# A change to a kernel

A Trainium2 kernel in raw Bass. Each change is traced through the code before it is run; then its result is given, and at the end why.

## The inputs

The reference program's inputs, by name, type and shape:

~~~text
x: float32 [16, 128, 512]
ctx_1024: float32 [16, 2048, 512]
L0_xattn_wq: float32 [512, 512]
L0_xattn_bq: float32 [512]
L0_xattn_wk: float32 [512, 512]
L0_xattn_bk: float32 [512]
L0_xattn_wv: float32 [512, 512]
L0_xattn_bv: float32 [512]
L0_xattn_wo: float32 [512, 512]
L0_xattn_bo: float32 [512]
L0_attn_in_proj_w: float32 [2048, 512]
L0_attn_conv_w: float32 [1024, 4]
L0_attn_conv_b: float32 [1024]
L0_attn_x_proj_w: float32 [64, 1024]
L0_attn_dt_proj_w: float32 [1024, 32]
L0_attn_dt_proj_b: float32 [1024]
L0_attn_A_log: float32 [1024, 16]
L0_attn_D: float32 [1024]
L0_attn_out_proj_w: float32 [512, 1024]
L0_attn_mlp_w1: float32 [2048, 512]
L0_attn_mlp_b1: float32 [2048]
L0_attn_mlp_w2: float32 [512, 2048]
L0_attn_mlp_b2: float32 [512]
L0_attn_norm1_w: float32 [512]
L0_ffn_cond: float32 [4, 2048, 256]
L0_ffn_mask: float32 [4, 2048]
L0_ffn_W_shared: float32 [512, 512]
L0_ffn_W_expert: float32 [512, 512]
L0_ffn_W_gate: float32 [512, 7]
L0_ffn_bias: float32 [512]
~~~

## The kernel

This version passes the check below. Parts that the changes do not touch are left out, as marked.

~~~python
from contextlib import ExitStack
import numpy as np
import concourse.bass as bass
from concourse import mybir
F32 = mybir.dt.float32
F32R = mybir.dt.float32r
ALU = mybir.AluOpType
ACT = mybir.ActivationFunctionType
AX = mybir.AxisListType
P = 128
LN_EPS = 1e-5
RMS_EPS = 1e-6
class Chain:
    def __init__(self, eng, sem):
        self.eng, self.sem, self.base, self.n = eng, sem, 0, 0
    def __call__(self, ins):
        self.n += 1
        ins.then_inc(self.sem, 1)
        self.eng.wait_ge(self.sem, self.base + self.n)
    def enter(self, i, per_iteration, before):
        self.base, self.n = i * per_iteration + before, 0
# ... lines 22 to 28 stand in the diff
    blocks = keys // block_keys
    per_block = block_keys // P
    tiles = keys // P
    hd = width // heads
    row_tiles = P // hd
    scale = float(hd) ** -0.5
    queries = P
    assert heads == chunks * row_tiles and per_block == chunks and row_tiles == 4
    QW = chunks * queries
    BANKS = 7
    k_per_batch = blocks * chunks
    max_units = blocks * chunks * 2
    exp_units = tiles * row_tiles
    sum_units = tiles * 2
    PROJ, MAX = 1, 3
    group = 4
    q_steps = batches // group
    T = group * queries
    assert q_steps == 4 and x.shape == (batches, queries, width)
    with ExitStack() as ctx:
# ... lines 49 to 55 stand in the diff
        c_hi = sb("c_hi", [P, 2, chunks, block_keys], F32R)
        c_lo = sb("c_lo", [P, 2, chunks, block_keys], F32R)
        k_hi, k_lo = sb("k_hi", [P, chunks, keys], F32R), sb("k_lo", [P, chunks, keys], F32R)
        v_sb = sb("v_sb", [P, tiles, width])
        probs = sb("probs", [P, 4, 2, QW])
        prob_sums = sb("prob_sums", [P, row_tiles, QW])
        q_raw = sb("q_raw", [P, chunks, queries])
        q_hi, q_lo = sb("q_hi", [P, chunks, queries], F32R), sb("q_lo", [P, chunks, queries], F32R)
# ... lines 64 to 70 stand in the diff
        bk_sb, bv_sb, bq_sb = sb("bk_sb", [P, chunks]), sb("bv_sb", [P, chunks]), sb("bq_sb", [P, chunks])
        eps, minus_half = sb("q_eps", [P, group]), sb("q_minus_half", [P, group])
        wait_taker = sb("q_wait_taker", [P, 1])
# ... lines 74 to 79 stand in the diff
        wq_hi, wq_lo = (k_lo[:, n, :].rearrange("p (k o) -> p k o", o=width) for n in range(2))
        xn_hi = [k_hi[:, par, :].rearrange("p (k t) -> p k t", t=T) for par in range(2)]
# ... lines 82 to 85 left out
        scores = ctx.enter_context(nc.psum_tensor("scores", [P, BANKS, QW], F32))
# ... lines 87 to 90 left out
        o_acc = ctx.enter_context(nc.psum_tensor("o_acc", [P, QW], F32))
# ... lines 92 to 97 left out
        proj_ready = sem("proj_ready")
# ... lines 99 to 102 left out
        summed, pv_done = sem("a_summed"), sem("pv_done")
        den_ready, den_inverted, normalised = sem("den_ready"), sem("den_inverted"), sem("a_normalised")
        assert row_tiles == 4 and tiles % 2 == 0
        attn_ready, attn_stored = sem("attn_ready"), sem("attn_stored")
# ... lines 107 to 111 left out
        product_ready, q_ready = sem("q_product_ready"), sem("q_ready")
# ... lines 113 to 119 stand in the diff
        def block_cols(s):
# ... lines 121 to 123 left out
        def score_bank(t, j):
# ... lines 125 to 132 stand in the diff
            def load_x(i):
# ... lines 134 to 138 left out
            sp.dma_start(wq, wq_t.rearrange("(k p) o -> p k o", p=P)).then_inc(wq_loaded, 16)
            load_x(1)
            for dst, src in ((bq_sb, bq), (bk_sb, bk), (bv_sb, bv)):
                sp.dma_start(dst[:], src).then_inc(bias_loaded, 16)
            sp.dma_start(v_sb[:, 0:chunks, :], wk_t.rearrange("(k p) o -> p k o", p=P)).then_inc(wk_loaded, 16)
            sp.dma_start(v_sb[:, chunks:2 * chunks, :], wv_t.rearrange("(k p) o -> p k o", p=P)
                         ).then_inc(wv_loaded, 16)
            load_x(2)
            sp.dma_start(bo_rows[:], bo.partition_broadcast(P)).then_inc(bo_loaded, 16)
# ... lines 148 to 151 left out
            sp.dma_start(q_raw[:], q_dram[0]).then_inc(q_loaded, 16)
# ... lines 153 to 157 left out
            def batch(i, first, last):
                for s in range(blocks):
                    if s < blocks - 1 or not last:
                        sp.wait_ge(c_lo_ready, i * blocks + s + 1)
                        load(*((i, s + 1) if s < blocks - 1 else (i + 1, 0)))
# ... lines 163 to 165 left out
                    if s == 1 and not first:
                        sp.wait_ge(attn_ready, i * chunks + chunks)
                        sp.dma_start(attn_dram[i - 1], out_sb[:]).then_inc(attn_stored, 16)
                    if s == 2:
                        sp.wait_ge(bo_added, i + 1)
                        sp.dma_start(x_dram[i], x_tile).then_inc(x_stored, 16)
                if not last:
                    sp.wait_ge(x_stored, (i + 1) * 16)
                    sp.dma_start(q_raw[:], q_dram[i + 1]).then_inc(q_loaded, 16)
            batch(0, True, False)
# ... lines 176 to 187 stand in the diff
            pool.wait_ge(ident_ready, 3)
            pool.affine_select(out=ident[:], in_=ident[:], compare_op=ALU.not_equal, fill=1.0, base=0,
                               pattern=[[-1, P]], channel_multiplier=1).then_inc(ident_ready, 1)
            pool.memset(neg_max_pad[:], 0.0).then_inc(ident_ready, 1)
            pool.memset(ones_f[:], 1.0).then_inc(ident_ready, 1)
            def low_part(n, slot):
                pool.wait_ge(c_hi_ready, n + 1)
                pool.tensor_tensor(c_lo[:, slot], c_raw[:], c_hi[:, slot].bitcast(F32),
                                   ALU.subtract).then_inc(c_lo_ready, 1)
            def make_rstd(i):
                pool.wait_ge(moments_ready, i + 1)
                pool.tensor_tensor(rstd[:], moments[:, :, 1], eps[:], ALU.add).then_inc(rstd_ready, 1)
                pool.wait_ge(rstd_ready, i * 2 + 1)
                pool.tensor_tensor(rstd[:], rstd[:], minus_half[:], ALU.pow).then_inc(rstd_ready, 1)
            def add_bo(i):
                pool.wait_ge(x_tile_loaded, (i + 1) * 16)
                pool.tensor_tensor(x_tile, x_tile, bo_rows[:], ALU.add).then_inc(bo_added, 1)
            for i in range(q_steps):
                make_rstd(i)
            low_part(0, 0)
            low_part(1, 1)
            pool.wait_ge(bo_loaded, 16)
            add_bo(0)
            for s in range(2, blocks):
                low_part(s, s % 2)
            with pool.Fori(1, batches) as i:
                low_part(i * blocks, 0)
                low_part(i * blocks + 1, 1)
# ... lines 216 to 223 stand in the diff
                    act.wait_ge(turned, i * group + b + 1)
# ... lines 225 to 241 left out
            def batch(i):
                for s in range(blocks):
                    n = i * blocks + s
                    for g in range(chunks):
                        act.wait_ge(proj_ready, n * 2 * chunks + g + 1)
                        act.activation(k_hi[:, g, block_cols(s)], proj[:, g % 2, :], ACT.Identity,
                                       bias=bk_sb[:, g:g + 1]).then_inc(k_hi_ready, 1)
                    for r in range(per_block):
                        if s == blocks - 1 and r == per_block - 1:
                            break
                        act.wait_ge(proj_ready, n * 2 * chunks + chunks + r + 1)
                        if s == 0 and r == 0:
                            act.wait_ge(pv_done, i * tiles + 2)
                        act.copy(v_sb[:, s * per_block + r, :], value_bank(s, r)).then_inc(v_ready, 1)
                for t in range(tiles):
                    act.wait_ge(scores_ready, i * tiles + t + 1)
                    act.wait_ge(pv_done, i * tiles + t + 1)
# ... lines 259 to 263 left out
                    if t == 0:
                        act.wait_ge(proj_ready, (i + 1) * blocks * 2 * chunks)
# ... lines 266 to 273 stand in the diff
            dve.wait_ge(ident_ready, 6)
            dve.tensor_copy(ident_r[:], ident[:])
            def split_weights(n, loaded, hi, lo):
                dve.wait_ge(loaded, 16)
# ... lines 278 to 284 left out
            def normalise(i):
                dve.wait_ge(x_loaded[i], 16)
                for b in range(group):
                    ins = dve.bn_stats(stats[:, b, :], x_sb[i][:, b, :])
# ... lines 289 to 291 left out
                for b in range(group):
                    ins = dve.bn_aggr(moments[:, b, :], stats[:, b, :])
# ... lines 294 to 297 left out
                for b in range(group):
                    ins = dve.tensor_scalar(xn[:, b, :], x_sb[i][:, b, :], moments[:, b, 0:1],
                                            rstd[:, b:b + 1], ALU.subtract, ALU.mult)
# ... lines 301 to 339 left out
            def divide(i, g):
                n = i * chunks + g
                qs = slice(g * queries, (g + 1) * queries)
                if g == 0:
                    dve.wait_ge(den_ready, i + 1)
                    dve.wait_ge(attn_stored, (i + 1) * 16)
                dve.reciprocal(out_sb[:, g, :], misc[:, qs]).then_inc(den_inverted, 1)
                dve.wait_ge(den_inverted, n + 1)
                dve.tensor_tensor(out_sb[:, g, :], o_acc[:, qs], out_sb[:, g, :], ALU.mult).then_inc(normalised, 1)
                dve.wait_ge(normalised, n + 1)
                dve.tensor_tensor(out_sb[:, g, :], out_sb[:, g, :], bv_sb[:, g:g + 1].to_broadcast([P, queries]),
                                  ALU.add).then_inc(attn_ready, 1)
# ... lines 352 to 360 left out
            def batch(i, first, last):
                split_queries(i)
                for s in range(blocks):
                    n = i * blocks + s
                    low_keys(n, s, 0)
                    low_keys(n, s, 1)
                    if s == 0 and not first:
                        divide(i - 1, 0)
                    for g in range(chunks):
                        if g + 2 < chunks:
                            low_keys(n, s, g + 2)
                        if g == 2 and (s < blocks - 1 or not last):
                            if s > 0 or not first:
                                dve.wait_ge(proj_ready, n * 2 * chunks)
                            high_part(n + 1, (s + 1) % 2)
                        reduce_max(i, s, g)
                    if s == 0 and not first:
                        for g in range(1, chunks):
                            divide(i - 1, g)
# ... lines 380 to 386 left out
            batch(0, True, False)
# ... lines 388 to 397 stand in the diff
                pe.wait_ge(xn_ready, i + 1)
# ... lines 399 to 431 left out
            def project(out, products, part=None):
# ... lines 433 to 438 left out
                if end == len(steps):
                    ins.then_inc(proj_ready, 1)
            def project_k(i, s, g, first):
                n, slot = i * blocks + s, s % 2
# ... lines 443 to 456 left out
            def project_v(i, s, r, part=None):
                n, slot = i * blocks + s, s % 2
                pe.wait_ge(weights_split, 2)
                if s == blocks - 1 and r == per_block - 1:
                    if part == 0:
                        pe.wait_ge(attn_ready, (i + 1) * chunks)
# ... lines 463 to 471 left out
            def score_for_max(i, s, g, first):
# ... lines 473 to 476 left out
                pe.wait_ge(k_hi_ready, (i * blocks + s) * chunks + g + 1)
# ... lines 478 to 513 left out
            def values(i, t):
                if t == 0:
                    pe.wait_ge(v_ready, (i + 1) * k_per_batch + chunks)
                pe.wait_ge(exp_done, i * exp_units + row_tiles * (t + 1))
                for g in range(chunks):
                    for j in range(row_tiles):
                        h = g * row_tiles + j
                        ins = pe.matmul(o_acc[head_rows(j), g * queries:(g + 1) * queries],
                                        v_sb[:, t, h * hd:(h + 1) * hd],
                                        probs[:, (2 * t + j // 2) % 4, j % 2, g * queries:(g + 1) * queries],
                                        start=(t == 0 and g == 0), stop=(t == tiles - 1),
                                        skip_group_check=True, tile_position=(0, j * hd))
                ins.then_inc(pv_done, 1)
            def sum_over_keys(i):
                pe.wait_ge(summed, (i + 1) * sum_units + 4)
                for j in range(row_tiles):
                    ins = pe.matmul(misc[head_rows(j), :], ones_f[:], prob_sums[:, j, :],
                                    start=True, stop=True, tile_position=(0, j * hd))
                ins.then_inc(den_ready, 1)
            def enter(i, first):
                project_k(i, 0, 0, first)
                if not first:
                    values(i - 1, tiles - 1)
                project_k(i, 0, 1, first)
                if not first:
                    sum_over_keys(i - 1)
                project_k(i, 0, 2, first)
            def batch(i, first, last):
                for s in range(blocks):
# ... lines 543 to 552 left out
                    if s < blocks - 1:
                        project_v(i, s, 3)
                turn_neg_max(i)
                project_v(i, blocks - 1, 3, 0)
                score_tile(i, 0)
                project_v(i, blocks - 1, 3, 1)
                for t in range(1, tiles):
                    score_tile(i, t)
                    values(i, t - 1)
                if not last:
                    enter(i + 1, False)
            enter(0, True)
            batch(0, True, False)
# ... lines 566 to 575 stand in the diff
    rank = w_dt_t.shape[0]
    states = a_log.shape[2]
    chunks, inner_chunks = width // P, inner // P
    group = 2
    steps = batches // group
    T = group * seq
    pairs = inner_chunks // 2
    SG = 2
    groups = states // SG
    units = groups * pairs
    rows = rank + 2 * states
    half = inner_chunks // 2
    LAST_PAIR_AT = units - groups
    assert seq == P and inner_chunks == 2 * chunks == 8 and rows == 64 and pairs == 4 and taps == 4
    assert steps % 2 == 0 and rank % 32 == 0
# ... lines 591 to 602 left out
    with ExitStack() as ctx:
        def sb(name, shape, dt=F32):
            return ctx.enter_context(nc.sbuf_tensor(name, shape, dt))
# ... lines 606 to 622 stand in the diff
        xn_t = sb("b_xn_t", [P, chunks, T])
# ... lines 624 to 652 stand in the diff
        xn_ready, turned, xn_t_ready = sem("b_xn_ready"), sem("b_turned_ready"), sem("b_xn_t_ready")
        x_product, tap_ready, x_taken = sem("b_x_product"), sem("b_tap_ready"), sem("b_x_taken")
# ... lines 655 to 672 left out
                                                  sem("b_zm_stored"))
# ... lines 674 to 680 stand in the diff
            return tokens.rearrange("p (b t) -> p b t", t=seq)
# ... lines 682 to 687 left out
        def run_steps(eng, front, body, finish):
            front(0, 0)
            body(0, 0, True, False)
            for i in range(1, steps - 1):
# ... lines 692 to 699 stand in the diff
            sp.dma_start(x1[:], x_v[0]).then_inc(x_loaded, 16)
            w_in_v = w_in_t.rearrange("(k p) o -> p k o", p=P)
            for part in range(2):
                cols = slice(part * inner, (part + 1) * inner)
                sp.dma_start(w_in[:, :, cols], w_in_v[:, :, cols]).then_inc((x_half_loaded, z_half_loaded)[part], 16)
                if part == 0:
                    sp.dma_start(conv_w_sb[:], conv_w).then_inc(x_half_loaded, 16)
# ... lines 707 to 716 stand in the diff
            def store_bc(j):
                sp.wait_ge(dbc_ready, j + 1)
                sp.dma_start(bc_dram[j], bc_rows[rank:rows, :]).then_inc(bc_stored, 16)
                sp.wait_ge(bc_stored, (j + 1) * 16)
            def load_bc(j, g):
                for which in range(2):
                    row = which * states + g * SG
                    sp.dma_start(bc[:, g, which], bc_dram[j, row:row + SG, :].partition_broadcast(P)
# ... lines 725 to 751 left out
            def finish():
                sp.wait_ge(zm_ready, steps)
                sp.dma_start(zm_v[steps - 1], mix[:]).then_inc(zm_stored, 16)
# ... lines 755 to 763 stand in the diff
                               pattern=[[-1, P]], channel_multiplier=1).then_inc(ready, 1)
            pool.memset(eps_ln[:], LN_EPS).then_inc(ready, 1)
            pool.memset(eps_rms[:], RMS_EPS).then_inc(ready, 1)
            pool.memset(zeros[:], 0.0).then_inc(ready, 1)
            pool.memset(minus_half[:], -0.5).then_inc(ready, 1)
            pool.wait_ge(ready, 6)
            pool.memset(dt_low[rank:rank + 1, :], 1.0).then_inc(ready, 1)
            pool.wait_ge(ready, 7)
            def make_rstd(n, out, variance, eps, done):
                pool.tensor_tensor(out[:], variance, eps[:], ALU.add).then_inc(done, 1)
                pool.wait_ge(done, n * 2 + 1)
                pool.tensor_tensor(out[:], out[:], minus_half[:], ALU.pow).then_inc(done, 1)
            def norm_rstd(j):
                pool.wait_ge(moments_ready, (j + 1) * group)
                make_rstd(j, rstd, moments[:, :, 1], eps_ln, rstd_ready)
                pool.wait_ge(rstd_ready, (j + 1) * 2)
                pool.tensor_tensor(shift_ln[:], moments[:, :, 0], rstd[:], ALU.mult).then_inc(shift_ready, 1)
# ... lines 781 to 786 stand in the diff
                                   ALU.mult).then_inc(weighted, 1)
# ... lines 788 to 800 left out
                                   ALU.mult).then_inc(dt_u_ready, 1)
# ... lines 802 to 807 stand in the diff
            def body(i, par, first, last):
                j = i + 1
                for m in range(units):
# ... lines 811 to 816 left out
                    pool.tensor_tensor(
                        drive[:, m % 4], dt_u[:, 2 * p:2 * p + 2, :].unsqueeze(1).to_broadcast([P, SG, 2, T]),
                        bc[:, g, 0].unsqueeze(2).to_broadcast([P, SG, 2, T]), ALU.mult
# ... lines 820 to 830 left out
                    if not last:
# ... lines 832 to 835 left out
                        if m == POOL_DT_H0:
# ... lines 837 to 844 stand in the diff
                    act.wait_ge(sum_ready, t * group + b + 1)
                    act.activation(squares, mix[:, b, :], ACT.Square, scale=float(width) ** -0.5,
                                   accum_out=mean_sq[:, b:b + 1]).then_inc(squared, 1)
                    act.wait_ge(squared, t * group + b + 1)
            def scale_out(t):
                act.wait_ge(weighted, t + 1)
                for b in range(group):
                    ins = act.activation(mix[:, b, :], mix[:, b, :], ACT.Copy, scale=out_rstd[:, b:b + 1])
                ins.then_inc(zm_ready, 1)
            def layernorm(j, par):
# ... lines 855 to 857 left out
                for b in range(group):
                    ins = act.activation(xn[:, par, b, :], x1[:, b, :], ACT.Identity, bias=shift_ln[:, b:b + 1],
                                         scale=rstd[:, b:b + 1])
# ... lines 861 to 866 left out
            def tap(j, par, n):
                act.wait_ge(x_product, j * pairs + n + 1)
# ... lines 869 to 886 left out
            def take_dbc(j, first):
# ... lines 888 to 891 left out
                act.copy(bc_rows[rank:rows, :], work[rank:rows, 0, 0:T]).then_inc(dbc_ready, 1)
# ... lines 893 to 912 left out
            def front(j, par):
                layernorm(j, par)
                take_turned(j)
                act.wait_ge(x_half_loaded, X_HALF_LOADED)
                for n in range(pairs):
                    tap(j, par, n)
                act.wait_ge(loaded, LOADED)
                act.activation(a_neg[:], a_neg[:], ACT.Exp).then_inc(a_ready, 1)
# ... lines 921 to 931 left out
            def body(i, par, first, last):
                j = i + 1
                for m in range(units):
# ... lines 935 to 938 left out
                    slot = decay[:, m % 2].rearrange("p (q t) -> p q t", t=seq)
                    act.copy(slot[:, :, 0], zeros[:])
                    for s in range(SG):
                        for cc in range(2):
                            c, q = 2 * p + cc, (s * 2 + cc) * group
                            ins = act.activation(slot[:, q:q + group, 1:], by_batch(dt[:, par, c, :])[:, :, 1:], ACT.Exp,
                                                 scale=a_neg[:, c, g * SG + s:g * SG + s + 1])
# ... lines 946 to 980 left out
            def finish():
                take_squares(steps - 1)
# ... lines 983 to 990 stand in the diff
            dve.wait_ge(ready, 7)
            def add_heads(j, b, bank):
# ... lines 993 to 997 left out
                chain(dve.bn_stats(stats[:, b, :], x1[:, b, :]))
                dve.memset(wait_taker[:], 0.0)
                dve.bn_aggr(moments[:, b, :], stats[:, b, :]).then_inc(moments_ready, 1)
# ... lines 1001 to 1037 left out
                    dve.tensor_tensor(mix[:, b, :], work[:, b, :], xn[:, par, b, :], ALU.add).then_inc(sum_ready, 1)
            def front(j, par):
# ... lines 1040 to 1045 stand in the diff
                dve.wait_ge(a_ready, 1)
                dve.tensor_scalar(a_neg[:], a_neg[:], -1.0, None, ALU.mult).then_inc(a_ready, 1)
# ... lines 1048 to 1051 left out
            def body(i, par, first, last):
                j = i + 1
                chain.base, chain.n = (i + 1) * FRONT_LINKS, 0
                for m in range(units):
# ... lines 1056 to 1058 left out
                    dve.tensor_tensor_scan(decay[:, m % 2], decay[:, m % 2],
                                           drive[:, m % 4].rearrange("p n c t -> p (n c t)"),
# ... lines 1061 to 1069 left out
                    dve.tensor_tensor(drive[:, m % 4],
                                      decay[:, m % 2].rearrange("p (n c t) -> p n c t", c=2, t=T),
                                      bc[:, g, 1].unsqueeze(2).to_broadcast([P, SG, 2, T]),
# ... lines 1073 to 1083 left out
            def finish():
# ... lines 1085 to 1092 stand in the diff
            def project_heads(j, b, first):
# ... lines 1094 to 1116 left out
            def project_in_x(j, n):
# ... lines 1118 to 1123 left out
                ins.then_inc(x_product, 1)
# ... lines 1125 to 1133 left out
            def project_x(j, par):
                pe.wait_ge(u_ready, j + 1)
                for c in range(inner_chunks):
                    ins = pe.matmul(work[0:rows, 0, 0:T], w_x[:, c], u[:, par, c, :],
                                    start=(c == 0), stop=(c == inner_chunks - 1))
                ins.then_inc(dbc_product, 1)
            def project_dt(j, h):
# ... lines 1141 to 1145 left out
                for c in range(half):
                    col = (h * half + c) * P
                    ins = pe.matmul(work[:, c // 2, (c % 2) * T:(c % 2 + 1) * T], w_dt[:, col:col + P],
                                    dt_low[:], start=True, stop=True)
                ins.then_inc(dt_product, 1)
# ... lines 1151 to 1156 stand in the diff
                        ins = pe.matmul(work[:, b, :], gate[:, par, c, b * P:(b + 1) * P], w_out[:, c, :],
                                        start=(c == 0), stop=(c == inner_chunks - 1))
                    if p == pairs - 1:
                        ins.then_inc(out_ready, 1)
# ... lines 1161 to 1166 stand in the diff
                    project_in_x(j, n)
                pe.wait_ge(z_half_loaded, Z_HALF_LOADED)
                for cc in range(2):
                    project_in_z(j, 0, cc)
                pe.wait_ge(loaded, LOADED)
# ... lines 1172 to 1174 left out
                for n in range(1, pairs):
# ... lines 1176 to 1181 stand in the diff
                    p, g = m // groups, m % groups
                    if g == 0:
                        pe.wait_ge(y_ready, i * pairs + p + 1)
                        for cc in range(2):
                            c = 2 * p + cc
                            pe.matmul(y_ps[:, cc * T:(cc + 1) * T], d_diag[:, c], u[:, par, c, :],
                                      start=(cc == 0), stop=False, skip_group_check=True)
                    pe.wait_ge(y_part, i * units + m + 1 + 2)
                    for s in range(SG):
                        ins = pe.matmul(y_ps[:], ident[:], drive[:, m % 4, s].rearrange("p c t -> p (c t)"),
                                        start=False, stop=(g == groups - 1 and s == SG - 1), skip_group_check=True)
# ... lines 1193 to 1209 left out
                        project_out(i, par, PE_OUT.index(m), last)
# ... lines 1211 to 1216 stand in the diff
    gates = w_gate.shape[1]
    chunks, hidden_chunks = width // P, hidden // P
    group = 2
    steps = batches // group
    T = group * P
# ... lines 1222 to 1229 left out
    with ExitStack() as ctx:
        def sb(name, shape, dt=F32):
            return ctx.enter_context(nc.sbuf_tensor(name, shape, dt))
        def psum(name, shape):
            return ctx.enter_context(nc.psum_tensor(name, shape, F32))
        def sem(name):
            return ctx.enter_context(nc.semaphore(name))
        w1_hi, w1_lo = sb("c_w1_hi", [P, chunks, hidden], F32R), sb("c_w1_lo", [P, chunks, hidden], F32R)
        w2_hi, w2_lo = sb("c_w2_hi", [P, hidden_chunks, width], F32R), sb("c_w2_lo", [P, hidden_chunks, width], F32R)
        w_s, w_e = sb("c_w_s", [P, chunks, width]), sb("c_w_e", [P, chunks, width])
        w_g = sb("c_w_g", [P, chunks, gates])
        b1_sb = sb("c_b1", [P, hidden_chunks])
        b2_sb, norm_sb, bias_sb = sb("c_b2", [P, width]), sb("c_norm", [P, width]), sb("c_bias", [P, width])
        ident = sb("c_ident", [P, P])
        eps_ln, eps_rms = sb("c_eps_ln", [P, group]), sb("c_eps_rms", [P, group])
        minus_half = sb("c_minus_half", [P, group])
        wait_taker = sb("c_wait_taker", [P, 1])
        zm = sb("c_zm", [P, 2, group, width])
        x1 = sb("c_x1", [P, group, width])
# ... lines 1249 to 1251 left out
        mix = sb("c_mix", [P, group, width])
        xf = sb("c_xf", [P, group, width])
        out_sb = xf
        squares, mean_sq = sb("c_squares", [P, width]), sb("c_mean_sq", [P, group])
        rms_rstd, rstd = sb("c_rms_rstd", [P, group]), sb("c_rstd", [P, group])
        stats, moments = sb("c_stats", [P, group, 6]), sb("c_moments", [P, group, 2])
# ... lines 1258 to 1286 left out
        block = ctx.enter_context(nc.Block())
# ... lines 1288 to 1294 left out
        def _(sp):
            sp.sem_inc(out_stored, 16)
            w1_v = w1_t.rearrange("(k p) o -> p k o", p=P)
            w2_v = w2_t.rearrange("(m p) o -> p m o", p=P)
            sp.dma_start(zm[:, 0], zm_v[0]).then_inc(zm_loaded, 16)
            for n in range(pieces):
                if n >= 2:
                    sp.wait_ge(w1_split, n - 1)
                sp.dma_start(w1_raw[n % 2], w1_v[:, :, n * piece * P:(n + 1) * piece * P]
                             ).then_inc(w1_loaded[n % 2], 16)
                if n >= 2:
                    sp.wait_ge(w2_split, n - 1)
                sp.dma_start(w2_raw[n % 2], w2_v[:, n * piece:(n + 1) * piece, :]).then_inc(w2_loaded[n % 2], 16)
                if n == 1:
                    for dst, src in ((b1_sb[:], b1), (b2_sb[:], b2.partition_broadcast(P)),
                                     (norm_sb[:], norm_w.partition_broadcast(P)),
                                     (bias_sb[:], bias.partition_broadcast(P))):
                        sp.dma_start(dst, src).then_inc(consts_loaded, 16)
            sp.wait_ge(w2_split, pieces)
            sp.dma_start(x1[:], x1_v[0]).then_inc(x1_loaded, 16)
            sp.wait_ge(zm_loaded, 16)
            sp.dma_start(zm[:, 1], zm_v[1]).then_inc(zm_loaded, 16)
            for dst, src in ((w_g[:], w_gate.rearrange("(k p) o -> p k o", p=P)),
                             (w_s[:], w_shared_t.rearrange("(k p) o -> p k o", p=P)),
                             (w_e[:], w_expert_t.rearrange("(k p) o -> p k o", p=P))):
                sp.dma_start(dst, src).then_inc(experts_loaded, 16)
            def body(i, par, first, last):
                if first:
                    return
                if not last:
                    sp.wait_ge(mix_ready, i * group + group)
                    sp.dma_start(zm[:, 1 - par], zm_v[i + 1]).then_inc(zm_loaded, 16)
                sp.wait_ge(x2_ready, i)
                sp.dma_start(x1[:], x1_v[i]).then_inc(x1_loaded, 16)
                sp.wait_ge(ffn_taken, i * group + 1)
                sp.dma_start(out_v[i - 1], out_sb[:]).then_inc(out_stored, 16)
            run_steps(sp, body)
            sp.wait_ge(ffn_taken, steps * group + 1)
            sp.dma_start(out_v[steps - 1], out_sb[:]).then_inc(out_stored, 16)
            sp.wait_ge(out_stored, 16 * (steps + 1))
        CONSTS_LOADED, EXPERTS_LOADED = 4 * 16, 3 * 16
        @block.gpsimd
        def _(pool):
            pool.memset(ident[:], 0.0).then_inc(ready, 1)
            pool.memset(eps_ln[:], LN_EPS).then_inc(ready, 1)
            pool.memset(eps_rms[:], RMS_EPS).then_inc(ready, 1)
            pool.memset(minus_half[:], -0.5).then_inc(ready, 1)
            pool.memset(logits[:], LOWEST).then_inc(ready, 1)
            pool.wait_ge(ready, 5)
            pool.affine_select(out=ident[:], in_=ident[:], compare_op=ALU.not_equal, fill=1.0, base=0,
                               pattern=[[-1, P]], channel_multiplier=1).then_inc(ready, 1)
            for n in range(pieces):
                rows = slice(n * piece, (n + 1) * piece)
                pool.wait_ge(w2_high, n + 1)
                pool.tensor_tensor(w2_lo[:, rows, :], w2_raw[n % 2], w2_hi[:, rows, :].bitcast(F32),
                                   ALU.subtract).then_inc(w2_split, 1)
            def make_rstd(n, out, variance, eps, done):
                pool.tensor_tensor(out[:], variance, eps[:], ALU.add).then_inc(done, 1)
                pool.wait_ge(done, n * 2 + 1)
                pool.tensor_tensor(out[:], out[:], minus_half[:], ALU.pow).then_inc(done, 1)
            def body(t, par, first, last):
                pool.wait_ge(consts_loaded, CONSTS_LOADED)
                pool.wait_ge(zm_turned, (t + 1) * group)
                pool.tensor_tensor(zm[:, par], zm[:, par], b2_sb[:].unsqueeze(1).to_broadcast([P, group, width]),
                                   ALU.add).then_inc(zm_biased, 1)
                pool.wait_ge(squared, (t + 1) * group)
                make_rstd(t, rms_rstd, mean_sq[:], eps_rms, rms_ready)
                pool.wait_ge(moments_ready, t + 1)
                make_rstd(t, rstd, moments[:, :, 1], eps_ln, rstd_ready)
            run_steps(pool, body)
        @block.scalar
        def _(act):
# ... lines 1367 to 1372 left out
            def take_squares(t):
                for b in range(group):
                    act.wait_ge(mix_ready, t * group + b + 1 + group)
                    act.activation(squares[:], mix[:, b, :], ACT.Square, scale=float(width) ** -0.5,
                                   accum_out=mean_sq[:, b:b + 1]).then_inc(squared, 1)
# ... lines 1378 to 1412 left out
        def _(dve):
# ... lines 1414 to 1538 left out
        def _(pe):
# ... lines 1540 to 1622 left out
def perceiver_layer(nc, i, out):
    batches, seq, width = i["x"].shape
    heads_shape = (batches, P, width // P, seq)
    q_dram = nc.dram_tensor("q_scratch", heads_shape, F32).ap()
    x_dram = nc.dram_tensor("x_scratch", (batches, seq, width), F32).ap()
# ... lines 1628 to 1638 stand in the diff
    import concourse.bacc as bacc
# ... lines 1640 to 1644 left out
    laid_out = {
        "x": a["x"],
        "ctx": a["ctx_1024"].transpose(0, 2, 1),
        "xattn_wq": a["xattn_wq"].T, "xattn_wk": a["xattn_wk"].T, "xattn_wv": a["xattn_wv"].T,
        "xattn_wo": a["xattn_wo"].T,
        "xattn_bq": by_channel(a["xattn_bq"]), "xattn_bk": by_channel(a["xattn_bk"]),
        "xattn_bv": by_channel(a["xattn_bv"]), "xattn_bo": a["xattn_bo"],
        "in_proj_w": a["in_proj_w"].T, "conv_w": by_channel(a["conv_w"]), "conv_b": by_channel(a["conv_b"]),
        "x_proj_w": a["x_proj_w"].T, "dt_proj_w": a["dt_proj_w"].T, "dt_proj_b": a["dt_proj_b"][None, :],
        "A_log": by_channel(a["A_log"]), "D": by_channel(a["D"]), "out_proj_w": a["out_proj_w"].T,
        "norm1_w": a["norm1_w"], "mlp_w1": a["mlp_w1"].T, "mlp_b1": by_channel(a["mlp_b1"]),
# ... lines 1656 to 1667 left out
~~~

## The check

Each version is built for the chip and then run in the instruction-level simulator with its race detector on. The run must end, and the outputs must be finite and agree with the reference within bounds. A version can fail by a data race, a semaphore race, a deadlock, NaN or inf, wrong values, a read of memory that it has not written, or a refusal by the build. The simulator fills memory that was never written with NaN and refuses most reads of bytes that still belong to an earlier tile.

## Change 1, to the kernel above

~~~diff
--- before.py
+++ after.py
@@ -22,7 +22,7 @@
     def leave(self, per_iteration, iterations, before):
         assert self.n == per_iteration, (self.n, per_iteration)
         self.base, self.n = 0, before + per_iteration * iterations
-def cross_attention(nc, x, wq_t, bq, ctx_t, wk_t, wv_t, bk, bv, bo, q_dram, attn_dram, x_dram, heads):
+def cross_attention(nc, x, wq_t, bq, ctx_t, wk_t, wv_t, bk, bv, bo, q_dram, attn_dram, x_dram, heads, semaphores):
     batches, width, keys = ctx_t.shape
     chunks = width // P
     block_keys = 512
@@ -49,7 +49,7 @@
         def sb(name, shape, dt=F32):
             return ctx.enter_context(nc.sbuf_tensor(name, shape, dt))
         def sem(name):
-            return ctx.enter_context(nc.semaphore(name))
+            return semaphores.enter_context(nc.semaphore(name))
         wk_hi, wk_lo = sb("wk_hi", [P, chunks, width], F32R), sb("wk_lo", [P, chunks, width], F32R)
         wv_hi, wv_lo = sb("wv_hi", [P, chunks, width], F32R), sb("wv_lo", [P, chunks, width], F32R)
         c_raw = sb("c_raw", [P, chunks, block_keys])
@@ -64,7 +64,6 @@
         max_parts = sb("max_parts", [P, chunks, row_tiles, blocks])
         neg_max_pad = sb("neg_max_pad", [P, chunks * row_tiles, hd])
         neg_max = sb("neg_max", [P, QW], F32R)
-        out_sb = sb("attn_out_sb", [P, chunks, queries])
         ident = sb("a_ident", [P, P])
         ident_r = sb("ident_r", [P, P], F32R)
         ones_f = sb("ones_f", [P, hd])
@@ -74,6 +73,7 @@
         stats, moments = sb("q_stats", [P, group, 6]), sb("q_moments", [P, group, 2])
         rstd = sb("q_rstd", [P, group])
         bo_rows = sb("bo_rows", [P, width])
+        out_sb = sb("attn_out_sb", [P, chunks, queries])
         x_tile = q_raw[:].rearrange("p g t -> p (g t)")
         wq = v_sb[:, 2 * chunks:3 * chunks, :]
         q_out = v_sb[:, 3 * chunks:4 * chunks, :].rearrange("p b (g t) -> p b g t", t=queries)
@@ -113,7 +113,6 @@
         q_stored = sem("q_stored")
         bo_loaded, x_tile_loaded = sem("a_bo_loaded"), sem("a_x_tile_loaded")
         bo_added, x_stored = sem("a_bo_added"), sem("a_x_stored")
-        block = ctx.enter_context(nc.Block())
         ctx_v = ctx_t.rearrange("b (k p) s -> b p k s", p=P)
         x_v = x.rearrange("(s b) t d -> s t b d", b=group)
         q_v = q_dram.rearrange("(s b) p g t -> s p b g t", b=group)
@@ -125,8 +124,7 @@
             return scores[:, (row_tiles * t + j) % BANKS, :]
         def value_bank(s, r):
             return o_acc[:] if s == blocks - 1 and r == per_block - 1 else proj[:, r % 2, :]
-        @block.sync
-        def _(sp):
+        def run_sync(sp):
             sp.sem_inc(attn_stored, 16)
             def load(b, s):
                 sp.dma_start(c_raw[:], ctx_v[b, :, :, block_cols(s)]).then_inc(ctx_loaded, 16)
@@ -176,12 +174,15 @@
             with sp.Fori(1, batches - 1) as i:
                 batch(i, False, False)
             batch(batches - 1, False, True)
-            sp.wait_ge(attn_ready, (batches + 1) * chunks)
-            sp.dma_start(attn_dram[batches - 1], out_sb[:]).then_inc(attn_stored, 16)
-            sp.wait_ge(attn_stored, 16 * (batches + 1))
+            sp.wait_ge(proj_ready, batches * blocks * 2 * chunks)
+            sp.wait_ge(attn_stored, 16 * batches)
             sp.wait_ge(x_stored, 16 * batches)
-        @block.gpsimd
-        def _(pool):
+            def store_last():
+                sp.wait_ge(attn_ready, (batches + 1) * chunks)
+                sp.dma_start(attn_dram[batches - 1], out_sb[:]).then_inc(attn_stored, 16)
+                sp.wait_ge(attn_stored, 16 * (batches + 1))
+            return store_last
+        def run_gpsimd(pool):
             pool.memset(ident[:], 0.0).then_inc(ident_ready, 1)
             pool.memset(eps[:], LN_EPS).then_inc(ident_ready, 1)
             pool.memset(minus_half[:], -0.5).then_inc(ident_ready, 1)
@@ -216,8 +217,8 @@
                 add_bo(i)
                 for s in range(2, blocks):
                     low_part(i * blocks + s, s % 2)
-        @block.scalar
-        def _(act):
+            pool.wait_ge(proj_ready, batches * blocks * 2 * chunks)
+        def run_scalar(act):
             act.sem_inc(v_ready, chunks)
             def high_queries(i):
                 for b in range(group):
@@ -266,8 +267,7 @@
                         act.copy(v_sb[:, tiles - 1, :], value_bank(blocks - 1, per_block - 1)).then_inc(v_ready, 1)
             with act.Fori(0, batches) as i:
                 batch(i)
-        @block.vector
-        def _(dve):
+        def run_vector(dve):
             dve.sem_inc(max_taken, 2)
             dve.sem_inc(summed, 4)
             dve.sem_inc(attn_ready, chunks)
@@ -388,10 +388,11 @@
             with dve.Fori(1, batches - 1) as i:
                 batch(i, False, False)
             batch(batches - 1, False, True)
-            for g in range(chunks):
-                divide(batches - 1, g)
-        @block.tensor
-        def _(pe):
+            def divide_last():
+                for g in range(chunks):
+                    divide(batches - 1, g)
+            return divide_last
+        def run_tensor(pe):
             pe.sem_inc(pv_done, 2)
             pe.wait_ge(ident_ready, 6)
             def turn_queries(i):
@@ -566,10 +567,15 @@
             with pe.Fori(1, batches - 1) as i:
                 batch(i, False, False)
             batch(batches - 1, False, True)
-            values(batches - 1, tiles - 1)
-            sum_over_keys(batches - 1)
+            def values_last():
+                values(batches - 1, tiles - 1)
+                sum_over_keys(batches - 1)
+            def attention_done(eng):
+                eng.wait_ge(attn_ready, (batches + 1) * chunks)
+            return values_last, attention_done
+        return run_sync, run_gpsimd, run_scalar, run_vector, run_tensor
 def mamba(nc, x, attn_dram, wo_t, w_in_t, conv_w, conv_b, w_x_t, w_dt_t, dt_b, a_log, d_skip,
-          w_out_t, norm_w, x1_dram, zm_dram):
+          w_out_t, norm_w, x1_dram, zm_dram, semaphores):
     batches, seq, width = x.shape
     inner = w_out_t.shape[0]
     taps = conv_w.shape[2]
@@ -606,17 +612,22 @@
         def psum(name, shape):
             return ctx.enter_context(nc.psum_tensor(name, shape, F32))
         def sem(name):
-            return ctx.enter_context(nc.semaphore(name))
+            return semaphores.enter_context(nc.semaphore(name))
         wo = sb("b_wo", [P, chunks, width])
         w_in = sb("b_w_in", [P, chunks, 2 * inner])
         w_x = sb("b_w_x", [P, inner_chunks, rows])
         w_dt = sb("b_w_dt", [rank + 1, inner])
-        w_out = sb("b_w_out", [P, inner_chunks, width])
-        norm_sb = sb("b_norm", [P, width])
         conv_w_sb, conv_b_sb = sb("b_conv_w", [P, inner_chunks, taps]), sb("b_conv_b", [P, inner_chunks])
         a_neg, d_sb = sb("b_a", [P, inner_chunks, states]), sb("b_d", [P, inner_chunks])
         ident = sb("b_ident", [P, P])
-        d_diag = sb("b_d_diag", [P, inner_chunks, P])
+        zeros = sb("b_zeros", [P, SG * 2 * group])
+        stats, moments = sb("b_stats", [P, group, 6]), sb("b_moments", [P, group, 2])
+        eps_ln, eps_rms = sb("b_eps_ln", [P, group]), sb("b_eps_rms", [P, group])
+        minus_half = sb("b_minus_half", [P, group])
+        wait_taker = sb("b_wait_taker", [P, 1])
+        shift_ln = sb("b_shift_ln", [P, group])
+        rstd, out_rstd, mean_sq = sb("b_rstd", [P, group]), sb("b_out_rstd", [P, group]), sb("b_mean_sq", [P, group])
+        dt_low = sb("b_dt_low", [rank + 1, T])
         attn = sb("b_attn", [P, group, chunks, P])
         x1 = sb("b_x1", [P, group, width])
         xn = sb("b_xn", [P, 2, group, width])
@@ -624,29 +635,24 @@
         u = sb("b_u", [P, 2, inner_chunks, T])
         gate = sb("b_gate", [P, 2, inner_chunks, T])
         bc_rows = sb("b_bc_rows", [rows, T])
-        dt_low = sb("b_dt_low", [rank + 1, T])
         dt = sb("b_dt", [P, 2, inner_chunks, T])
         dt_u = sb("b_dt_u", [P, inner_chunks, T])
         bc = sb("b_bc", [P, groups, 2, SG, T])
+        drive = sb("b_drive", [P, 4, SG, 2, T])
         mix = sb("b_mix", [P, group, width])
         spare = sb("b_spare", [P, group * width])
-        zeros = sb("b_zeros", [P, SG * 2 * group])
-        drive = sb("b_drive", [P, 4, SG, 2, T])
-        stats, moments = sb("b_stats", [P, group, 6]), sb("b_moments", [P, group, 2])
-        eps_ln, eps_rms = sb("b_eps_ln", [P, group]), sb("b_eps_rms", [P, group])
-        minus_half = sb("b_minus_half", [P, group])
-        wait_taker = sb("b_wait_taker", [P, 1])
-        shift_ln = sb("b_shift_ln", [P, group])
-        rstd, out_rstd, mean_sq = sb("b_rstd", [P, group]), sb("b_out_rstd", [P, group]), sb("b_mean_sq", [P, group])
+        d_diag = sb("b_d_diag", [P, inner_chunks, P])
+        w_out = sb("b_w_out", [P, inner_chunks, width])
+        norm_sb = sb("b_norm", [P, width])
         e_neg = (x1[:].rearrange("p b d -> p (b d)"), mix[:].rearrange("p b d -> p (b d)"))
         e_round = (attn[:].rearrange("p b g t -> p (b g t)"), spare[:])
         squares = spare[:, 0:width]
-        decay = psum("b_decay", [P, 2, SG * 2 * T])
         y_ps = psum("b_y", [P, 512])
         work = psum("b_work", [P, 3, 512])
+        decay = psum("b_decay", [P, 2, SG * 2 * T])
         ready = sem("b_ready")
         a_ready, diag_ready = sem("b_a_ready"), sem("b_diag_ready")
-        wo_loaded, loaded = sem("b_wo_loaded"), sem("b_loaded")
+        wo_loaded, loaded, out_loaded = sem("b_wo_loaded"), sem("b_loaded"), sem("b_out_loaded")
         x_half_loaded, z_half_loaded = sem("b_x_half_loaded"), sem("b_z_half_loaded")
         attn_loaded, x_loaded = sem("b_attn_loaded"), sem("b_x_loaded")
         o_ready, x1_ready, x1_stored = sem("b_o_ready"), sem("b_x1_ready"), sem("b_x1_stored")
@@ -674,7 +680,6 @@
         moments_ready, rstd_ready, out_rstd_ready = sem("b_moments_ready"), sem("b_rstd_ready"), sem("b_out_rstd")
         shift_ready = sem("b_shift_ready")
         dve_order = sem("b_dve_order")
-        block = ctx.enter_context(nc.Block())
         attn_v = attn_dram.rearrange("(s b) p g t -> s p b g t", b=group)
         x_v, x1_v, zm_v = (t.rearrange("(s b) t d -> s t b d", b=group) for t in (x, x1_dram, zm_dram))
         def by_batch(tokens):
@@ -692,8 +697,7 @@
                 body(i, i % 2, False, False)
             body(steps - 1, 1, False, True)
             finish()
-        @block.sync
-        def _(sp):
+        def run_sync(sp, store_last):
             sp.sem_inc(zm_stored, 32)
             sp.dma_start(attn[:], attn_v[0]).then_inc(attn_loaded, 16)
             sp.dma_start(wo[:], wo_t.rearrange("(k p) o -> p k o", p=P)).then_inc(wo_loaded, 16)
@@ -707,10 +711,11 @@
                     sp.dma_start(conv_b_sb[:], conv_b).then_inc(x_half_loaded, 16)
             for dst, src in ((w_x[:], w_x_t.rearrange("(k p) o -> p k o", p=P)),
                              (w_dt[0:rank, :], w_dt_t), (w_dt[rank:rank + 1, :], dt_b),
-                             (a_neg[:], a_log), (d_sb[:], d_skip),
-                             (norm_sb[:], norm_w.partition_broadcast(P)),
-                             (w_out[:], w_out_t.rearrange("(k p) o -> p k o", p=P))):
+                             (a_neg[:], a_log), (d_sb[:], d_skip)):
                 sp.dma_start(dst, src).then_inc(loaded, 16)
+            store_last()
+            sp.dma_start(norm_sb[:], norm_w.partition_broadcast(P)).then_inc(out_loaded, 16)
+            sp.dma_start(w_out[:], w_out_t.rearrange("(k p) o -> p k o", p=P)).then_inc(out_loaded, 16)
             def store_x1(j):
                 sp.wait_ge(xn_ready, j + 1)
                 sp.dma_start(x1_v[j], x1[:]).then_inc(x1_stored, 16)
@@ -755,9 +760,8 @@
                 sp.wait_ge(x1_stored, 16 * steps)
                 sp.wait_ge(zm_stored, 16 * (steps + 2))
             run_steps(sp, front, body, finish)
-        X_HALF_LOADED, Z_HALF_LOADED, LOADED = 3 * 16, 16, 7 * 16
-        @block.gpsimd
-        def _(pool):
+        X_HALF_LOADED, Z_HALF_LOADED, LOADED, OUT_LOADED = 3 * 16, 16, 5 * 16, 2 * 16
+        def run_gpsimd(pool):
             pool.memset(ident[:], 0.0).then_inc(ready, 1)
             pool.wait_ge(ready, 1)
             pool.affine_select(out=ident[:], in_=ident[:], compare_op=ALU.not_equal, fill=1.0, base=0,
@@ -781,6 +785,7 @@
                 pool.wait_ge(shift_ready, j * 2 + 1)
                 pool.tensor_tensor(shift_ln[:], zeros[:, 0:group], shift_ln[:], ALU.subtract).then_inc(shift_ready, 1)
             def weigh_out(t):
+                pool.wait_ge(out_loaded, OUT_LOADED)
                 pool.wait_ge(squared, (t + 1) * group)
                 make_rstd(t, out_rstd, mean_sq[:], eps_rms, out_rstd_ready)
                 pool.tensor_tensor(mix[:], mix[:], norm_sb[:].unsqueeze(1).to_broadcast([P, group, width]),
@@ -802,6 +807,7 @@
             def front(j, par):
                 norm_rstd(j)
                 pool.wait_ge(loaded, LOADED)
+                pool.wait_ge(x_product, 1)
                 pool.tensor_tensor(d_diag[:], ident[:].unsqueeze(1).to_broadcast([P, inner_chunks, P]),
                                    d_sb[:].unsqueeze(2).to_broadcast([P, inner_chunks, P]),
                                    ALU.mult).then_inc(diag_ready, 1)
@@ -837,8 +843,7 @@
                             make_dt(j, 1 - par, 0)
                             make_dt_u(j, 1 - par, 0)
             run_steps(pool, front, body, lambda: weigh_out(steps - 1))
-        @block.scalar
-        def _(act):
+        def run_scalar(act):
             act.wait_ge(ready, 7)
             def take_squares(t):
                 for b in range(group):
@@ -983,8 +988,7 @@
                 scale_out(steps - 1)
             run_steps(act, front, body, finish)
         FRONT_LINKS = group + pairs * (taps - 2)
-        @block.vector
-        def _(dve):
+        def run_vector(dve, divide_last):
             chain = Chain(dve, dve_order)
             dve.sem_inc(y_part, 2)
             dve.sem_inc(y_ready, 1)
@@ -1040,6 +1044,7 @@
                 chain.base, chain.n = 0, 0
                 for b in range(group):
                     add_heads(j, b, 2 - b)
+                divide_last()
                 dve.wait_ge(x_half_loaded, X_HALF_LOADED)
                 for n in range(pairs):
                     convolve(j, par, n)
@@ -1085,8 +1090,7 @@
                 end_pair(steps - 1, 1, pairs - 1)
                 add_input(steps - 1, 1, True)
             run_steps(dve, front, body, finish)
-        @block.tensor
-        def _(pe):
+        def run_tensor(pe, values_last, attention_done):
             pe.sem_inc(summed, 4)
             pe.wait_ge(ready, 7)
             pe.wait_ge(wo_loaded, 16)
@@ -1151,6 +1155,7 @@
             def project_out(i, par, p, last):
                 pe.wait_ge(y_ready, i * pairs + p + 2)
                 if p == 0:
+                    pe.wait_ge(out_loaded, OUT_LOADED)
                     pe.wait_ge(t_taken, (i + (1 if last else 2)) * 2)
                 for b in range(group):
                     for c in (2 * p, 2 * p + 1):
@@ -1161,6 +1166,7 @@
             def front(j, par):
                 for b in range(group):
                     project_heads(j, b, True)
+                values_last()
                 turn(j, par)
                 pe.wait_ge(x_half_loaded, X_HALF_LOADED)
                 for n in range(pairs):
@@ -1176,6 +1182,7 @@
                     for cc in range(2):
                         project_in_z(j, n, cc)
                 pe.wait_ge(diag_ready, 1)
+                attention_done(pe)
             def body(i, par, first, last):
                 j = i + 1
                 for m in range(units):
@@ -1211,6 +1218,7 @@
             def finish():
                 project_out(steps - 1, 1, pairs - 1, True)
             run_steps(pe, front, body, finish)
+        return run_sync, run_gpsimd, run_scalar, run_vector, run_tensor
 def feed_forward(nc, x1_dram, zm_dram, w1_t, b1, w2_t, b2, norm_w, w_gate, w_shared_t, w_expert_t, bias, out):
     batches, _, width = x1_dram.shape
     hidden = w2_t.shape[0]
@@ -1628,11 +1636,34 @@
     attn_dram = nc.dram_tensor("attn_scratch", heads_shape, F32).ap()
     x1_dram = nc.dram_tensor("x1_scratch", (batches, seq, width), F32).ap()
     zm_dram = nc.dram_tensor("zm_scratch", (batches, seq, width), F32).ap()
-    cross_attention(nc, i["x"], i["xattn_wq"], i["xattn_bq"], i["ctx"], i["xattn_wk"], i["xattn_wv"], i["xattn_bk"],
-                    i["xattn_bv"], i["xattn_bo"], q_dram, attn_dram, x_dram, heads=16)
-    mamba(nc, x_dram, attn_dram, i["xattn_wo"], i["in_proj_w"], i["conv_w"], i["conv_b"],
-          i["x_proj_w"], i["dt_proj_w"], i["dt_proj_b"], i["A_log"], i["D"], i["out_proj_w"], i["norm1_w"],
-          x1_dram, zm_dram)
+    with ExitStack() as semaphores:
+        attention = cross_attention(nc, i["x"], i["xattn_wq"], i["xattn_bq"], i["ctx"], i["xattn_wk"], i["xattn_wv"],
+                                    i["xattn_bk"], i["xattn_bv"], i["xattn_bo"], q_dram, attn_dram, x_dram, 16,
+                                    semaphores)
+        state_space = mamba(nc, x_dram, attn_dram, i["xattn_wo"], i["in_proj_w"], i["conv_w"], i["conv_b"],
+                            i["x_proj_w"], i["dt_proj_w"], i["dt_proj_b"], i["A_log"], i["D"], i["out_proj_w"],
+                            i["norm1_w"], x1_dram, zm_dram, semaphores)
+        block = semaphores.enter_context(nc.Block())
+        @block.sync
+        def _(sp):
+            store_last = attention[0](sp)
+            state_space[0](sp, store_last)
+        @block.gpsimd
+        def _(pool):
+            attention[1](pool)
+            state_space[1](pool)
+        @block.scalar
+        def _(act):
+            attention[2](act)
+            state_space[2](act)
+        @block.vector
+        def _(dve):
+            divide_last = attention[3](dve)
+            state_space[3](dve, divide_last)
+        @block.tensor
+        def _(pe):
+            values_last, attention_done = attention[4](pe)
+            state_space[4](pe, values_last, attention_done)
     feed_forward(nc, x1_dram, zm_dram, i["mlp_w1"], i["mlp_b1"], i["mlp_w2"], i["mlp_b2"], i["norm1_w"],
                  i["W_gate"], i["W_shared"], i["W_expert"], i["bias"], out)
 def kernel(**inputs):
~~~

### Trace

1. Diff, in order.
 - `cross_attention` takes `semaphores`, and `sem` enters that stack.
 - `out_sb` is allocated last, after `bo_rows`.
 - The attention block is gone, and its five bodies become `run_*` functions.
 - SP's tail waits on `proj_ready`, `attn_stored` and `x_stored`, then returns `store_last`.
 - Pool's tail waits on `proj_ready`.
 - Vector returns `divide_last`; PE returns `values_last` and `attention_done`.
 - `mamba` gets the same stack, a new SBUF order, and PSUM order `y_ps`, `work`, `decay`.
 - `out_loaded` is new, `LOADED` is 5*16 and `OUT_LOADED` is 2*16. `norm_sb` and `w_out` load after `store_last()`.
 - Pool waits on `out_loaded` in `weigh_out` and on `x_product` before `d_diag`.
 - Vector runs `divide_last()` after `add_heads`. PE runs `values_last()` after `project_heads`, waits on `out_loaded` at p == 0, and calls `attention_done(pe)` at the end of its front.
 - `perceiver_layer` builds one Block for both phases.

2. Constants. `assert q_steps == 4` gives 16 batches. The `xn_hi` view needs keys = chunks*512, so keys = 2048, blocks = 4, tiles = 16, width = 512. In mamba T = 256, inner = 1024, rank = 32, states = 16, groups = 8, units = 32, steps = 8.

3. The attention `ExitStack` closes at its return, so mamba tensors take the same addresses while both run in one Block. Attention bytes per partition, without padding: wk/wv 0-32768, c_raw to 40960, c_hi to 57344, c_lo to 73728, k_hi to 106496, k_lo to 139264, v_sb to 172032, probs to 188416, prob_sums to 196608, q_raw/q_hi/q_lo to 202752, max_parts/neg_max_pad/neg_max to 207104, ident/ident_r/ones_f to 208256, small tensors including bv_sb to 208484, bo_rows to 210532, out_sb to 212580. The limit is about 208 KiB. The move of `out_sb` adds no byte, and about 250 remain before padding. Alignment padding is not visible here, but the same set of tensors was already placed.

4. Mamba bytes: wo to 8192, w_in to 40960, w_x to 43008, w_dt to 47104, conv/a/d to 47808, ident to 48320, small tensors to about 48476, dt_low to 49500, attn to 53596, x1 to 57692, xn to 65884, xn_t to 69980, u to 86364, gate to 102748, bc_rows to 103772, dt to 120156, dt_u to 128348, bc to 161116, drive to 177500, mix to 181596, spare to 185692, d_diag to 189788, w_out to 206172, norm_sb to 208220. All of it lies below out_sb.

5. Do SP's first loads and Pool's memsets hit live attention data? They cover 0-57692: wk/wv, c_raw, c_hi and the start of c_lo. SP and Pool both first wait `proj_ready >= batches * blocks * 2 * chunks` = 16*32 = 512. The last increment comes from `project_v(15, 3, 3, 1)`, the last reader of weights and context. MATMULs complete in program order, so every projection read is finished. The splitting reads of c_raw and c_hi on Pool and Vector fed those projections. Score tiles 1 to 15 still read k_hi/k_lo, from 73728 up, outside these writes.

6. Scalar and Vector begin mamba with `wait_ge(ready, 7)`, and `ready` follows Pool's wait, so the small tensors, x1, xn and xn_t (47808-69980) are written only over c_hi/c_lo.

7. DRAM. Mamba reads x_dram after SP's `x_stored` 256 for 16 stores. For attn_dram, `attn_stored` starts at 16 and batches 0 to 14 add 240: 256 = 16*batches. `attn_v[0]` needs batches 0 and 1. Batch 15 belongs to `attn_v[7]`; `store_last` issues its store on SP and waits for 272 before SP proceeds to any later attn load. A full count means landed data even where stores share the semaphore.

8. What stays live for the deferred tail? `values(15, 15)` reads v_sb tile 15 at 169984-172032 (drive slot 2) and probs slots (30+j//2)%4 = 2 and 3 at 180224-188416 (mix, spare, d_diag). `sum_over_keys` reads prob_sums (d_diag, w_out) and ones_f (norm_sb).
 - d_diag: Pool has `pool.wait_ge(x_product, 1)`. That increment sits on a matmul issued after `values_last()`, and MATMULs finish in order. Both tail readers are done.
 - w_out and norm_sb: issued after `store_last()`, whose wait is attn_ready 17*4 = 68, which needs `den_ready`.
 - drive, mix and spare: their writers use dt or the output path, fed by products later than `values_last()`. The exact front lines of `make_dt` are left out.
 - u, gate, dt and bc over k_hi/k_lo/v_sb: likewise fed by `x_product` or later, so after all score matmuls.

9. PSUM. Attention: scores banks 0-6, o_acc bank 7. Mamba: y_ps 0, work 1-3, decay 4-7. Score banks for t = 15 are 60..63 mod 7 = 4, 5, 6, 0; for t = 14 they are 0, 1, 2, 3. Can `project_heads` write work while Scalar still reads a score? Before leaving attention, PE runs `values(i, 14)`, which waits for exp_done through tile 14, so banks 1-3 are free; tile 15 uses none of them. The suspicion closes on that wait.

10. Where is `misc`? Its line is left out. In the old flow `enter` writes proj right after values(14) with tile 15 pending, so proj fits only in banks 1-3; two-slot maxima units fit four others, which suggests misc in bank 0. That is y_ps, first written in PE's body after `attention_done(pe)` waits for attn_ready 68. An inference, not a printed line.

11. Bank 7 (`o_acc`) against decay: Scalar writes decay in its body from `dt`. dt needs project_dt, project_x and `u_ready`, and u comes from Vector's `convolve`, queued behind `divide_last()`. `divide` waits on its own `normalised` product, itself past the o_acc read, so the read is complete. Front stages recur in the body while decay and y are busy, which points to work banks for them.

12. Deadlock? PE: project_heads needs wo, attn and ready, all issued before `store_last`. Then values_last needs exp_done (Scalar's finished loop) and `summed` 16*32+4 from the attention loops. Vector: add_heads needs o_ready and x1, then `divide_last` needs den_ready 16 and attn_stored 256, already reached. SP's store_last then gets 68 (4 initial + 64). Pool's x_product wait follows norm_rstd, which Scalar's layernorm needs, so turn and project_in_x can go on. LOADED = 80 is five DMAs, all before store_last. OUT_LOADED = 32 is waited for by PE and Pool only in output work. No cycle.

13. The chain count in Vector's front is unaffected: `divide` uses no Chain link. Closures of `divide_last` hold their own engine and `divide`. The Block is entered last on the shared stack, so it exits before any semaphore is released. Prefixed names keep `ready`, `summed` and others distinct. The full semaphore count cannot be formed, but the visible lists are below the 256 on the core, of which some are reserved.

14. Weighing: the riskiest new access is d_diag over probs slot 3 and prob_sums, closed by `pool.wait_ge(x_product, 1)`; next is y_ps over misc, closed by `attention_done(pe)`. No printed line gives a race, cycle or shortage. The remaining risk lies in left-out PSUM views and front stages. The forecast is a pass.

Verdict before the run: it passes the check (chance of passing: 85 in 100).

### Result

The version passed the check.

## Why change 1 passed

A near version failed with a data race:

~~~text
RaceCondition: Single-core race (core 0)
WRITE(b_d_diag) without proper synchronization with prior op READ(prob_sums) which is PE instruction #24965, but this WRITE is only synchronized with PE instructions through #24948.
Prior Instruction I-12553 :  PE Matmult wait:S[a_summed]>=516 out=[dt.float32@scores_set:[[3584, 32], [1, 512]]] in=[dt.float32@prob_sums_set:[[2048, 128], [1, 512]], dt.float32@ones_f_set:[[32, 128], [1, 32]]] start_tensor_calc=True stop_tensor_calc=True tile_size=(128, 32) tile_position=(0, 0) 
[cut]
~~~

From that version to this one:

~~~diff
--- before.py
+++ after.py
@@ -808,4 +808,5 @@
                 norm_rstd(j)
                 pool.wait_ge(loaded, LOADED)
+                pool.wait_ge(x_product, 1)
                 pool.tensor_tensor(d_diag[:], ident[:].unsqueeze(1).to_broadcast([P, inner_chunks, P]),
                                    d_sb[:].unsqueeze(2).to_broadcast([P, inner_chunks, P]),
~~~

The two phases share one Block, so mamba's SBUF is written while attention's tail is still reading. By the printed shapes `d_diag` covers bytes 185692 to 189788 per partition. That takes in the end of `probs` slot 3 and the start of `prob_sums`, which begins at 188416.

PE reads both in `values_last()`, issued after `project_heads`. `norm_rstd(j)` ties Pool only to `moments_ready`, which `add_heads` feeds from `project_heads`. `loaded` orders Pool behind DMAs, not behind the deferred matmuls.

`pool.wait_ge(x_product, 1)` is the line that closes it. That increment sits on a matmul of `project_in_x`, issued after `values_last()`, and the Trainium skill's TensorE page states that MATMULs start and complete in program order.

The near version lacks exactly that line. Its message names WRITE(b_d_diag) against PE #24965, synchronised only through #24948. The gap of 17 fits the 16 matmuls of `values` followed by the first of `sum_over_keys`. The wait `a_summed>=516` is 16*32+4, which marks the last batch.

Rule, from the message and the code: a write over reused bytes must be ordered behind the last reader, for example by a wait for an increment on that reader or on a later matmul of its engine. The pass is a simulator result; a chip run is not run.

The trace in hindsight. The forecast was right. Step 8 decided it: it placed `d_diag` over `probs` slot 3 and `prob_sums` and closed the overlap with `pool.wait_ge(x_product, 1)`, the one line the near version lacks. Step 10's bank for `misc` was an inference. The message confirms that `misc` lies in the `scores` tensor, but prints no start offset, so bank 0 stays unproved. Steps 8 and 11 leaned on left-out front lines for `drive`, `mix`, `spare` and the `work` banks. The pass settles those orders for the simulator, bears out step 12's finding of no cycle, and closes step 3's open point about padding.

To carry over. When two phases with reused SBUF are merged into one Block and the first phase's last reads are deferred, map each early write of the second phase to byte ranges and check that its wait covers an increment on the last deferred reader or on a later compute instruction of that reader's engine, not merely one from the second phase.
